# Rescheduling the last K/Q span and the V projections among the first score tiles, and moving the rounding of the gate and up weights from GpSimd to ScalarE

A Trainium2 kernel in raw Bass, reviewed for correctness before it was run.

## The reference

~~~python
import numpy as np
import jax
import jax.numpy as jnp
def _softmax(x, axis=-1):
    return jax.nn.softmax(x, axis=axis)
def _gelu(x):
    return jax.nn.gelu(x, approximate=True)
def _silu(x):
    return jax.nn.silu(x)
def _sigmoid(x):
    return jax.nn.sigmoid(x)
def _layernorm(x, axis=-1, eps=1e-05):
    m = jnp.mean(x, axis=axis, keepdims=True)
    v = jnp.var(x, axis=axis, keepdims=True)
    return (x - m) / jnp.sqrt(v + eps)
def _scatter_add(tgt, idx, src, axis=0):
    return tgt.at[idx].add(src)
def _segment_sum(src, seg, n):
    return jax.ops.segment_sum(src, seg, n)
kernel_name = 'mk_xattn_ffn_d1_seqx_r8_f5868a'
def setup_inputs(seed: int=0):
    np.random.seed(seed)
    _w = jnp.asarray
    def _rec_inputs():
        import jax
        import jax.numpy as jnp
        _rk = jax.random.key(seed)
        x = -0.0002928 + 1 * jax.random.normal(jax.random.fold_in(_rk, 1), (4, 256, 128), jnp.float32)
        _lenS = 256 - jax.random.randint(jax.random.fold_in(_rk, 7), (4,), 0, max(1, 256 // 4) + 1, jnp.int32)
        _lenS2 = 256 - jax.random.randint(jax.random.fold_in(_rk, 8), (4,), 0, max(1, 256 // 4) + 1, jnp.int32)
        _ctx_1024P = jax.random.normal(jax.random.fold_in(_rk, 11), (4, 16, 128), jnp.float32)
        _ctx_1024c = jax.random.dirichlet(jax.random.fold_in(_rk, 511), 0.3 * jnp.ones((16,), jnp.float32), (4, 256))
        _ctx_1024t = jnp.einsum('bsk,bkd->bsd', _ctx_1024c, _ctx_1024P)
        _ctx_1024t = _ctx_1024t * jax.lax.rsqrt(jnp.mean(jnp.square(_ctx_1024t)) + 1e-12) * 0.953939
        ctx_1024 = -1.39393e-06 + 0.999914 * (_ctx_1024t + 0.3 * jax.random.normal(jax.random.fold_in(_rk, 611), (4, 256, 128), jnp.float32))
        _validS = jnp.arange(256)[None, :] < _lenS[:, None]
        _validS2 = jnp.arange(256)[None, :] < _lenS2[:, None]
        _causal = jnp.tril(jnp.ones((256, 256), dtype=bool))
        mask_BxSxS2_ik0 = jnp.where(jnp.broadcast_to(_validS2[:, None, :], (4, 256, 256)), 0, 1).astype(jnp.int32)
        return (x, ctx_1024, mask_BxSxS2_ik0)
    x, ctx_1024, mask_BxSxS2_ik0 = _rec_inputs()
    def _L0_xattn_setup():
        import jax, jax.numpy as jnp
        import numpy as np
        D_MODEL = 128
        NUM_HEADS = 16
        D_K = D_MODEL // NUM_HEADS
        BATCH = 2
        SEQ = 256
        key = jax.random.key(seed)
        k = jax.random.split(key, 8)
        query = jax.random.normal(k[0], (BATCH, SEQ, D_MODEL), dtype=jnp.float32)
        key_t = jax.random.normal(k[1], (BATCH, SEQ, D_MODEL), dtype=jnp.float32)
        value = jax.random.normal(k[2], (BATCH, SEQ, D_MODEL), dtype=jnp.float32)
        mask = jnp.broadcast_to(jnp.tril(jnp.ones((SEQ, SEQ), dtype=jnp.int32)), (BATCH, SEQ, SEQ))
        scale = 1.0 / np.sqrt(D_MODEL)
        w_q = jax.random.normal(k[3], (D_MODEL, D_MODEL), dtype=jnp.float32) * scale
        w_k = jax.random.normal(k[4], (D_MODEL, D_MODEL), dtype=jnp.float32) * scale
        w_v = jax.random.normal(k[5], (D_MODEL, D_MODEL), dtype=jnp.float32) * scale
        w_o = jax.random.normal(k[6], (D_MODEL, D_MODEL), dtype=jnp.float32) * scale
        b_o = jnp.zeros((D_MODEL,), dtype=jnp.float32)
        return {'query': query, 'key': key_t, 'value': value, 'mask': mask, 'w_q': w_q, 'w_k': w_k, 'w_v': w_v, 'w_o': w_o, 'b_o': b_o}
    _L0_xattn_all = _L0_xattn_setup()
    _L0_xattn_in = {k: v for k, v in _L0_xattn_all.items() if k in ('w_q', 'w_k', 'w_v', 'w_o', 'b_o')}
    del _L0_xattn_all
    def _L0_ffn_setup():
        import jax, jax.numpy as jnp
        import numpy as np
        N_EXPERTS = 32
        TOP_K = 8
        N_GROUP = 4
        TOPK_GROUP = 2
        ROUTED_SCALING = 2.5
        def _gate(x, gate_w, gate_bias):
            T, E = (x.shape[0], gate_w.shape[0])
            logits = jnp.einsum('th,eh->te', x, gate_w)
            scores = jax.nn.sigmoid(logits)
            scores_choice = scores + gate_bias[None, :]
            grp = scores_choice.reshape(T, N_GROUP, E // N_GROUP)
            top2, _ = jax.lax.top_k(grp, 2)
            group_scores = top2.sum(-1)
            _, grp_idx = jax.lax.top_k(group_scores, TOPK_GROUP)
            group_mask = jax.nn.one_hot(grp_idx, N_GROUP, dtype=scores.dtype).sum(1)
            expert_mask = jnp.repeat(group_mask, E // N_GROUP, axis=1)
            masked = jnp.where(expert_mask > 0, scores_choice, 0.0)
            _, topk_idx = jax.lax.top_k(masked, TOP_K)
            topk_w = jnp.take_along_axis(scores, topk_idx, axis=1)
            topk_w = topk_w / (topk_w.sum(-1, keepdims=True) + 1e-20)
            topk_w = topk_w * ROUTED_SCALING
            return (topk_idx, topk_w)
        def _mlp(x, wg, wu, wd):
            return jnp.einsum('...i,hi->...h', jax.nn.silu(jnp.einsum('...h,ih->...i', x, wg)) * jnp.einsum('...h,ih->...i', x, wu), wd)
        key = jax.random.key(seed)
        ks = jax.random.split(key, 9)
        B, S, H, I = (2, 64, 128, 64)
        w = 0.02
        return {'hidden_states': jax.random.normal(ks[0], (B, S, H), jnp.float32), 'gate_w': jax.random.normal(ks[1], (N_EXPERTS, H), jnp.float32) * w, 'gate_bias': jax.random.normal(ks[2], (N_EXPERTS,), jnp.float32) * w, 'expert_gate': jax.random.normal(ks[3], (N_EXPERTS, I, H), jnp.float32) * w, 'expert_up': jax.random.normal(ks[4], (N_EXPERTS, I, H), jnp.float32) * w, 'expert_down': jax.random.normal(ks[5], (N_EXPERTS, H, I), jnp.float32) * w, 'shared_gate': jax.random.normal(ks[6], (2 * I, H), jnp.float32) * w, 'shared_up': jax.random.normal(ks[7], (2 * I, H), jnp.float32) * w, 'shared_down': jax.random.normal(ks[8], (H, 2 * I), jnp.float32) * w}
    _L0_ffn_all = _L0_ffn_setup()
    _L0_ffn_in = {k: v for k, v in _L0_ffn_all.items() if k in ('gate_w', 'gate_bias', 'expert_gate', 'expert_up', 'expert_down', 'shared_gate', 'shared_up', 'shared_down')}
    del _L0_ffn_all
    return {'x': x, 'ctx_1024': ctx_1024, 'mask_BxSxS2_ik0': mask_BxSxS2_ik0, 'L0_xattn_w_q': _L0_xattn_in['w_q'], 'L0_xattn_w_k': _L0_xattn_in['w_k'], 'L0_xattn_w_v': _L0_xattn_in['w_v'], 'L0_xattn_w_o': _L0_xattn_in['w_o'], 'L0_xattn_b_o': _L0_xattn_in['b_o'], 'L0_ffn_gate_w': _L0_ffn_in['gate_w'], 'L0_ffn_gate_bias': _L0_ffn_in['gate_bias'], 'L0_ffn_expert_gate': _L0_ffn_in['expert_gate'], 'L0_ffn_expert_up': _L0_ffn_in['expert_up'], 'L0_ffn_expert_down': _L0_ffn_in['expert_down'], 'L0_ffn_shared_gate': _L0_ffn_in['shared_gate'], 'L0_ffn_shared_up': _L0_ffn_in['shared_up'], 'L0_ffn_shared_down': _L0_ffn_in['shared_down']}
def reference(x, ctx_1024, mask_BxSxS2_ik0, L0_xattn_w_q, L0_xattn_w_k, L0_xattn_w_v, L0_xattn_w_o, L0_xattn_b_o, L0_ffn_gate_w, L0_ffn_gate_bias, L0_ffn_expert_gate, L0_ffn_expert_up, L0_ffn_expert_down, L0_ffn_shared_gate, L0_ffn_shared_up, L0_ffn_shared_down):
    import jax
    import jax.numpy as jnp
    def _L0_xattn_ref(query, key, value, mask, w_q, w_k, w_v, w_o, b_o):
        import jax, jax.numpy as jnp
        import numpy as np
        D_MODEL = 128
        NUM_HEADS = 16
        D_K = D_MODEL // NUM_HEADS
        BATCH = 2
        SEQ = 256
        b, s, _ = query.shape
        def split_heads(x):
            return x.reshape(b, s, NUM_HEADS, D_K).transpose(0, 2, 1, 3)
        Q = split_heads(query @ w_q.T)
        K = split_heads(key @ w_k.T)
        V = split_heads(value @ w_v.T)
        scores = jnp.einsum('bhqd,bhkd->bhqk', Q, K) / jnp.sqrt(jnp.asarray(D_K, dtype=Q.dtype))
        scores = jnp.where(mask[:, None, :, :] == 0, -1000000000.0, scores)
        attn = jax.nn.softmax(scores, axis=-1)
        out = jnp.einsum('bhqk,bhkd->bhqd', attn, V)
        out = out.transpose(0, 2, 1, 3).reshape(b, s, D_MODEL)
        return out @ w_o.T + b_o
    def _L0_ffn_ref(hidden_states, gate_w, gate_bias, expert_gate, expert_up, expert_down, shared_gate, shared_up, shared_down):
        import jax, jax.numpy as jnp
        import numpy as np
        N_EXPERTS = 32
        TOP_K = 8
        N_GROUP = 4
        TOPK_GROUP = 2
        ROUTED_SCALING = 2.5
        def _gate(x, gate_w, gate_bias):
            T, E = (x.shape[0], gate_w.shape[0])
            logits = jnp.einsum('th,eh->te', x, gate_w)
            scores = jax.nn.sigmoid(logits)
            scores_choice = scores + gate_bias[None, :]
            grp = scores_choice.reshape(T, N_GROUP, E // N_GROUP)
            top2, _ = jax.lax.top_k(grp, 2)
            group_scores = top2.sum(-1)
            _, grp_idx = jax.lax.top_k(group_scores, TOPK_GROUP)
            group_mask = jax.nn.one_hot(grp_idx, N_GROUP, dtype=scores.dtype).sum(1)
            expert_mask = jnp.repeat(group_mask, E // N_GROUP, axis=1)
            masked = jnp.where(expert_mask > 0, scores_choice, 0.0)
            _, topk_idx = jax.lax.top_k(masked, TOP_K)
            topk_w = jnp.take_along_axis(scores, topk_idx, axis=1)
            topk_w = topk_w / (topk_w.sum(-1, keepdims=True) + 1e-20)
            topk_w = topk_w * ROUTED_SCALING
            return (topk_idx, topk_w)
        def _mlp(x, wg, wu, wd):
            return jnp.einsum('...i,hi->...h', jax.nn.silu(jnp.einsum('...h,ih->...i', x, wg)) * jnp.einsum('...h,ih->...i', x, wu), wd)
        orig_shape = hidden_states.shape
        H = orig_shape[-1]
        residuals = hidden_states
        x = hidden_states.reshape(-1, H)
        topk_idx, topk_w = _gate(x, gate_w, gate_bias)
        g = jnp.einsum('th,eih->eti', x, expert_gate)
        u = jnp.einsum('th,eih->eti', x, expert_up)
        outs = jnp.einsum('eti,ehi->eth', jax.nn.silu(g) * u, expert_down)
        outs_t = jnp.transpose(outs, (1, 0, 2))
        gathered = jnp.take_along_axis(outs_t, topk_idx[:, :, None], axis=1)
        final = (gathered * topk_w[:, :, None]).sum(1)
        shared = _mlp(residuals, shared_gate, shared_up, shared_down)
        return final.reshape(orig_shape) + shared
    x = x + _L0_xattn_ref(_layernorm(x, axis=-1), ctx_1024, ctx_1024, mask_BxSxS2_ik0, L0_xattn_w_q, L0_xattn_w_k, L0_xattn_w_v, L0_xattn_w_o, L0_xattn_b_o)
    x = x + _L0_ffn_ref(_layernorm(x, axis=-1), L0_ffn_gate_w, L0_ffn_gate_bias, L0_ffn_expert_gate, L0_ffn_expert_up, L0_ffn_expert_down, L0_ffn_shared_gate, L0_ffn_shared_up, L0_ffn_shared_down)
    return x
_drawn_inputs = setup_inputs
def setup_inputs(seed=0):
    import zlib
    import numpy as np
    out = dict(_drawn_inputs(seed))
    spreads = {'L0_xattn_b_o': (0.0, 0.1)}
    factors = {'L0_ffn_gate_w': 8.0,
     'L0_ffn_gate_bias': 8.0,
     'L0_ffn_expert_gate': 8.0,
     'L0_ffn_expert_up': 8.0,
     'L0_ffn_expert_down': 8.0,
     'L0_ffn_shared_gate': 8.0,
     'L0_ffn_shared_up': 8.0,
     'L0_ffn_shared_down': 8.0}
    for name, (base, spread) in spreads.items():
        noise = np.random.default_rng([zlib.crc32(name.encode()), seed]).standard_normal(out[name].shape)
        drawn = base * np.exp(spread * noise) if base else spread * noise
        out[name] = jnp.asarray(drawn.astype(out[name].dtype))
    for name, factor in factors.items():
        out[name] = (out[name] * factor).astype(out[name].dtype)
    return out
~~~

## The kernel before

This version passed the check below.

Parts that the change does not touch are left out, as marked.

~~~python
from contextlib import ExitStack
import numpy as np
import concourse.bass as bass
from concourse import mybir
F32 = mybir.dt.float32
F32R = mybir.dt.float32r
BF16 = mybir.dt.bfloat16
I32 = mybir.dt.int32
ALU = mybir.AluOpType
ACT = mybir.ActivationFunctionType
AX = mybir.AxisListType
P = 128
B, S, D = 4, 256, 128
H, DK = 16, 8
T = B * S
NC = T // P
QC = S // P
PAIRS = H // 2
PARTS = 3
BLOCKS = 6
STACK = BLOCKS * DK
STACKM = STACK + PARTS
HALFP = P // 2
VW = 32
E, I = 32, 64
NG, GE = 4, 8
TOPK = 8
FF = E * I + 2 * I
NI = FF // P
HALF = T // 2
HC = HALF // P
MASKED = -float(2**30)
QSCALE = float(1.0 / np.sqrt(np.float32(DK)))
EPS = 1e-5
ROUTED_SCALING = 2.5
FILL = -3.0e38
TAKEN = 3.0e38
AHEAD = 12
SPANS = [(0, S), (S, S), (2 * S, 2 * S)]
def build(nc, x, ctxT, wqT, wkT, wvT, woT, bo, maskq, maskT, gwT, gbias, wgT, wuT, wdT,
          ident, identb, sel, ones, qk_dram, m_dram, outT):
    with ExitStack() as ctx:
        def sb(name, shape, dt):
            return ctx.enter_context(nc.sbuf_tensor(name, shape, dt))
        def psum(name, shape, dt=F32):
            return ctx.enter_context(nc.psum_tensor(name, shape, dt))
        def sem(name):
            return ctx.enter_context(nc.semaphore(name))
# ... lines 49 to 71 left out
        xnT = sb("xnT", [P, T], F32)
        qp = sb("qp", [P, PARTS, T], BF16)
        kp = sb("kp", [P, PARTS, T], BF16)
        rest_q = sb("rest_q", [P, HALF], F32)
        rest_k = sb("rest_k", [P, HALF], F32)
        stack = sb("stack", [P, PAIRS, 2, T], BF16)
        vs = sb("vs", [P, NC, H, VW], F32)
        top = sb("top", [P, B, QC, H], F32)
# ... lines 80 to 98 left out
        gb_sb = sb("gb_sb", [P, E], F32)
        w_sb = sb("w_sb", [P, FF], F32)
        wgh = sb("wgh", [P, FF], F32R)
        wgl = sb("wgl", [P, FF], F32R)
        wuh = sb("wuh", [P, FF], F32R)
        wul = sb("wul", [P, FF], F32R)
        m_flat = m_sb[:, :, :, :, :].rearrange("p a b c k -> p (a b c k)")
        wd_sb = m_flat[:, 0:FF].bitcast(F32).rearrange("p (c d) -> p c d", d=D)
# ... lines 107 to 136 left out
        d_xrest, d_ctxrest = sem("loaded_x_rest"), sem("loaded_ctx_rest")
        d_x, d_wq, d_wk, d_wv, d_wo = (sem(f"loaded_{n}") for n in ("x", "wq", "wk", "wv", "wo"))
        d_ctx, d_id, d_idb, d_bo = (sem(f"loaded_{n}") for n in ("ctx", "ident", "identb", "bo"))
        d_mq = [sem(f"loaded_maskq{b}") for b in range(B)]
        d_mt = [sem(f"loaded_maskT{b}") for b in range(B)]
        d_gw, d_gb, d_wg, d_wu, d_wd, d_sel, d_ones = (sem(f"loaded_{n}") for n in ("gw", "gb", "wg", "wu", "wd", "sel", "ones"))
        q_out = [sem(f"q_parts_in_dram{i}") for i in range(len(SPANS))]
        k_out = [sem(f"k_parts_in_dram{i}") for i in range(len(SPANS))]
        stack_in = [sem(f"stacks_loaded{i}") for i in range(len(SPANS))]
        m_out = [sem(f"maxima_in_dram{b}") for b in range(B)]
        m_in = [sem(f"maxima_loaded{b}") for b in range(B)]
# ... lines 148 to 152 left out
        rstd_ready = sem("rstd_ready")
        xn_ready = sem("xn_ready")
        xnT_ps = sem("xnT_ps")
        xnT_ready = sem("xnT_ready")
        k_ps, q_ps = sem("k_ps"), sem("q_ps")
        k_high, q_high = sem("k_high"), sem("q_high")
        k_rest, q_rest = sem("k_rest"), sem("q_rest")
        k_low, q_low = sem("k_low"), sem("q_low")
        v_ps = sem("v_ps")
        v_ready = sem("v_ready")
        dve_step = sem("dve_step")
        s_ready = sem("s_ready")
        top_ready = sem("top_ready")
        ntop_ready = sem("ntop_ready")
        ntopT_ready = sem("ntopT_ready")
        t_ready = sem("t_ready")
        p_ready = sem("p_ready")
        pv_done = sem("pv_done")
        oT_ready = sem("oT_ready")
        m_written = sem("m_written")
        m_read = sem("m_read")
        o_ready = sem("o_ready")
        onT_ready = sem("onT_ready")
        x1_ready = sem("x1_ready")
        var2_ready = sem("var2_ready")
        rstd2_ready = sem("rstd2_ready")
        xn2_ready = sem("xn2_ready")
        xh_ready, xl_ready = sem("xh_ready"), sem("xl_ready")
        w_split = sem("w_split")
        gw_split = sem("gw_split")
        eneg_ready = sem("eneg_ready")
        wparts_ready = sem("wparts_ready")
        wT_ready = sem("wT_ready")
        g_ready, u_ready, wb_ready = sem("g_ready"), sem("u_ready"), sem("wb_ready")
        gate_ready = sem("gate_ready")
        gu_ready = sem("gu_ready")
        hid_ready = sem("hid_ready")
        down_done = sem("down_done")
        yT_ready = sem("yT_ready")
        stored = sem("stored")
        uses = [("xnT", 0), ("xnT", 1), ("ntop", 0), ("xnT", 2)]
        for b in range(B):
            if b == B - 1:
                uses += [("eneg", 0)]
            if b >= 1:
                uses += [("o", b - 1, 1), ("on", b - 1), ("proj", b - 1)]
            if b + 1 < B:
                uses += [("ntop", b + 1)]
            if b >= 1:
                uses += [("xn2T", b - 1), ("logit", b - 1)]
            uses += [("o", b, 0)]
        uses += [("wT", 0), ("o", B - 1, 1), ("on", B - 1), ("proj", B - 1), ("xn2T", B - 1), ("logit", B - 1),
                 ("eneg", 1), ("wT", 1)]
        def use(*key):
            return uses.index(tuple(key))
        pair_col = [(b, p) for b in range(B) for p in range(PAIRS)]
        NP = len(pair_col)
        def span_of(b):
# ... lines 211 to 213 left out
        def _(sp):
# ... lines 215 to 221 left out
            sp.dma_start(x_sb[:, QC:NC, :], xv[:, QC:NC, :]).then_inc(d_xrest, 16)
            def to_dram(which, parts, i, part, count, block, times, out):
                t0, n = SPANS[i]
                src = parts[:, part:part + count, t0:t0 + n]
                if times > 1:
                    src = src.broadcast_to([P, times, n])
                sp.dma_start(qk_dram[block:block + count * times, :, which, t0:t0 + n].rearrange("c r t -> r c t"),
                             src).then_inc(out, 16)
            def k_to_dram(i):
                sp.wait_ge(k_low, i + 1)
                for block, count in ((0, 3), (3, 2), (5, 1)):
                    to_dram(1, kp, i, 0, count, block, 1, k_out[i])
            def q_to_dram(i):
                sp.wait_ge(q_high, 2 * i + 1)
                to_dram(0, qp, i, 0, 1, 0, 3, q_out[i])
                sp.wait_ge(q_high, 2 * i + 2)
                to_dram(0, qp, i, 1, 1, 3, 2, q_out[i])
                sp.wait_ge(q_low, i + 1)
                to_dram(0, qp, i, 2, 1, 5, 1, q_out[i])
            def stacks_back(i):
                t0, n = SPANS[i]
                sp.wait_ge(k_out[i], 48)
                sp.wait_ge(q_out[i], 48)
                src = qk_dram.rearrange("c (d j p) w t -> j (c d) (p w) t", d=DK, j=2)
                for j in range(2):
                    sp.dma_start(stack[HALFP * j:HALFP * j + STACK, :, :, t0:t0 + n].rearrange("r p w t -> r (p w) t"),
                                 src[j, :, :, t0:t0 + n]).then_inc(stack_in[i], 16)
            k_to_dram(0)
            sp.dma_start(ctxT_sb[:, S:T], ctxT[:, S:T]).then_inc(d_ctxrest, 16)
# ... lines 251 to 253 left out
            sp.dma_start(idb_sb[:, :], identb).then_inc(d_idb, 16)
            sp.dma_start(wv_sb[:, :], wvT).then_inc(d_wv, 16)
            k_to_dram(1)
            q_to_dram(1)
# ... lines 258 to 273 left out
            sp.wait_ge(stored, 32)
        @block.gpsimd
        def _(pool):
            nc.gpsimd.memset(minus_half[:, :], -0.5).then_inc(pool_set, 1)
            pool.wait_ge(pool_set, 1)
            for n, (a, e) in enumerate(((0, QC), (QC, NC))):
                pool.wait_ge(var_ready, n + 1)
                nc.gpsimd.tensor_tensor(rstd[:, a:e], vareps[:, a:e], minus_half[:, a:e], ALU.pow).then_inc(rstd_ready, 1)
            nc.gpsimd.memset(vs[:, :, :, DK:DK + 1], 1.0)
            nc.gpsimd.memset(vs[:, :, :, DK + 1:VW], 0.0)
            nc.gpsimd.memset(gscore[:, :, NG:10], FILL)
            nc.gpsimd.memset(gtake[:, :, 2:8], FILL).then_inc(pool_set, 1)
            pool.wait_ge(stack_in[0], 32)
            for b in range(2, B):
                pool.dma_start(mq_sb[:, b, :, :], maskq[b].rearrange("(c p) k -> p c k", p=P)).then_inc(d_mq[b], 16)
            for b in range(B):
                pool.dma_start(mt_sb[:, b, :, :], maskT[b].rearrange("(c p) k -> p c k", p=P)).then_inc(d_mt[b], 16)
            for j in range(2):
                pool.dma_start(stack[HALFP * j + STACK:HALFP * j + STACKM, :, 1, :],
                               ones.rearrange("c (p t) -> c p t", p=PAIRS)).then_inc(d_ones, 16)
            for b in range(B):
                pool.wait_ge(d_mt[b], 16)
                nc.gpsimd.tensor_scalar(biast[:, b, :, :], mt_sb[:, b, :, :], 0.0, MASKED,
                                        ALU.is_equal, ALU.mult).then_inc(biast_ready, 1)
            pool.dma_start(bo_sb[:, :], bo.partition_broadcast(P)).then_inc(d_bo, 16)
            pool.dma_start(wo_sb[:, :], woT).then_inc(d_wo, 16)
            pool.dma_start(gw_sb[:, :], gwT).then_inc(d_gw, 16)
            pool.dma_start(gb_sb[:, :], gbias.partition_broadcast(P)).then_inc(d_gb, 16)
            pool.wait_ge(d_bo, 16)
            pool.wait_ge(xn_ready, NC)
            for c in range(NC):
                last = nc.gpsimd.tensor_tensor(xb_sb[:, c, :], x_sb[:, c, :], bo_sb[:, :], ALU.add)
            last.then_inc(bo_added, 1)
            pool.wait_ge(stack_in[len(SPANS) - 1], 32)
            pool.dma_start(w_sb[:, :], wgT).then_inc(d_wg, 16)
            pool.wait_ge(biasq_ready, B)
            pool.wait_ge(biast_ready, B)
            pool.dma_start(wd_sb[:, :, :], wdT.rearrange("(c p) d -> p c d", p=P)).then_inc(d_wd, 16)
            pool.dma_start(sel_sb, sel).then_inc(d_sel, 16)
            pool.wait_ge(d_gw, 16)
            nc.gpsimd.tensor_copy(gwh[:, :], gw_sb[:, :]).then_inc(gw_split, 1)
            pool.wait_ge(gw_split, 1)
            nc.gpsimd.tensor_tensor(gwl[:, :], gw_sb[:, :], gwh[:, :].bitcast(F32), ALU.subtract).then_inc(gw_split, 1)
            n = 0
            for loaded, hi, lo in ((d_wg, wgh, wgl), (d_wu, wuh, wul)):
                pool.wait_ge(loaded, 16)
                nc.gpsimd.tensor_copy(hi[:, :], w_sb[:, :]).then_inc(w_split, 1)
                n += 1
                pool.wait_ge(w_split, n)
                nc.gpsimd.tensor_tensor(lo[:, :], w_sb[:, :], hi[:, :].bitcast(F32), ALU.subtract).then_inc(w_split, 1)
                n += 1
                if loaded is d_wg:
                    pool.wait_ge(w_split, n)
                    pool.dma_start(w_sb[:, :], wuT).then_inc(d_wu, 16)
            for b in range(B):
                pool.wait_ge(var2_ready, b + 1)
                cs = slice(QC * b, QC * b + QC)
                nc.gpsimd.tensor_tensor(rstd2[:, cs], vareps2[:, cs], minus_half[:, cs], ALU.pow).then_inc(rstd2_ready, 1)
        @block.tensor
        def _(pe):
            def m_use(*key):
                n = use(*key)
                if n:
                    pe.wait_ge(m_read, n)
            def k_proj(i):
                t0, n = SPANS[i]
                if i:
                    pe.wait_ge(d_ctxrest, 16)
                    pe.wait_ge(k_rest, i)
                nc.tensor.matmul(t_ps[:, 0, 0:n], wk_sb[:, :], ctxT_sb[:, t0:t0 + n],
                                 start=True, stop=True).then_inc(k_ps, 1)
            def x_transposes(i):
                t0, n = SPANS[i]
                m_use("xnT", i)
                pe.wait_ge(xn_ready, (t0 + n) // P)
                for c in range(n // P):
                    last = nc.tensor.transpose(m_ps[:, c * P:(c + 1) * P], xn[:, t0 // P + c, :], id_sb[:, :])
                last.then_inc(m_written, 1)
            def q_proj(i):
                t0, n = SPANS[i]
                pe.wait_ge(xnT_ready, i + 1)
                if i:
                    pe.wait_ge(q_rest, i)
                nc.tensor.matmul(t_ps[:, 1, 0:n], wq_sb[:, :], xnT[:, t0:t0 + n],
                                 start=True, stop=True).then_inc(q_ps, 1)
            def v_proj(i):
                if i:
                    pe.wait_ge(v_ready, i)
                for c in range(4):
                    last = nc.tensor.matmul(o_ps[:, c * P:(c + 1) * P],
                                            ctxT_sb[:, (4 * i + c) * P:(4 * i + c + 1) * P], wv_sb[:, :],
                                            start=True, stop=True)
                last.then_inc(v_ps, 1)
            def scores(n):
                b, p = pair_col[n]
                t0 = b * S
                r = 2 * (n % 2)
                if n >= 2:
                    pe.wait_ge(top_ready, n - 1)
                if p == 0:
                    pe.wait_ge(biasq_ready, b + 1)
                    pe.wait_ge(stack_in[span_of(b)], 32)
                for j in range(2):
                    nc.tensor.matmul(s_ps[:, r + j, :], idb_sb[:, :], biasq[:, b, :, :],
                                     start=True, stop=False, skip_group_check=True)
                for c in range(QC):
                    for j in range(2):
                        rows = slice(HALFP * j, HALFP * j + STACK)
                        last = nc.tensor.matmul(s_ps[:, r + j, c * S:(c + 1) * S],
                                                stack[rows, p, 0, t0 + c * P:t0 + (c + 1) * P],
                                                stack[rows, p, 1, t0:t0 + S],
                                                start=False, stop=True, skip_group_check=True)
                last.then_inc(s_ready, 1)
            def scores_t(n):
                b, p = pair_col[n]
                t0 = b * S
                if n == 0:
                    pe.wait_ge(k_rest, len(SPANS))
                    pe.wait_ge(q_rest, len(SPANS))
                    pe.wait_ge(d_ones, 32)
                if p == 0:
                    pe.wait_ge(biast_ready, b + 1)
                    pe.wait_ge(m_in[b], 32)
                for j in range(2):
# ... lines 398 to 402 left out
                    for c in range(QC):
                        last = nc.tensor.matmul(t_ps[:, j, c * S:(c + 1) * S],
                                                stack[rows, p, 1, t0 + c * P:t0 + (c + 1) * P],
                                                stack[rows, p, 0, t0:t0 + S],
                                                start=False, stop=True, skip_group_check=True)
                    last.then_inc(t_ready, 1)
            def pv(q):
                b, g = divmod(q, 4)
                pe.wait_ge(p_ready, 4 * q + 4)
                if q == 0:
                    pe.wait_ge(v_ready, 2)
                    pe.wait_ge(pool_set, 2)
                if q >= 2 and q % 2 == 0:
# ... lines 416 to 476 left out
            def w_transpose(f):
                m_use("wT", f)
                pe.wait_ge(wparts_ready, f + 1)
                for c in range(HC):
                    last = nc.tensor.transpose(m_psb[0:PARTS * E, c * P:(c + 1) * P],
                                               wparts[:, HC * f + c, :, :], idb_sb[:, :])
                last.then_inc(m_written, 1)
            def y_bank(f):
                return o_ps if f == 0 else m_ps
            def residual(f):
                if f == 0:
                    pe.wait_ge(oT_ready, 2 * B)
                else:
                    m_use("wT", 1)
                    pe.wait_ge(m_read, use("wT", 1) + 1)
                pe.wait_ge(x1_ready, 2 * f + 2)
                for c in range(HC):
                    nc.tensor.matmul(y_bank(f)[:, c * P:(c + 1) * P], x1[:, HC * f + c, :], id_sb[:, :],
                                     start=(c == 0), stop=False, skip_group_check=True)
            def gate_up(f, i):
                k = f * NI + i
                t = slice(f * HALF, (f + 1) * HALF)
                w = slice(i * P, (i + 1) * P)
                if i == 0:
                    pe.wait_ge(xl_ready, 2 * f + 2)
                if k == 0:
                    pe.wait_ge(top_ready, NP)
                    pe.wait_ge(p_ready, 2 * NP)
                    pe.wait_ge(w_split, 4)
                    pe.wait_ge(d_sel, 16)
                for r, (hi, lo, ready, free) in enumerate(((wgh, wgl, g_ready, gate_ready),
                                                           (wuh, wul, u_ready, gu_ready))):
                    if k >= 2:
                        pe.wait_ge(free, k - 1)
                    out = s_ps[:, 2 * r + k % 2, :]
                    nc.tensor.matmul(out, hi[:, w], xh[:, t], start=True, stop=False)
                    nc.tensor.matmul(out, hi[:, w], xl[:, t], start=False, stop=False)
                    nc.tensor.matmul(out, lo[:, w], xh[:, t], start=False, stop=True).then_inc(ready, 1)
                if i < NI - 1:
                    if i == 0:
                        pe.wait_ge(wT_ready, f + 1)
                    if k >= 2:
                        pe.wait_ge(hid_ready, k - 1)
                    nc.tensor.matmul(t_ps[:, k % 2, :], sel_sb[:, w], wT[:, t],
                                     start=True, stop=True).then_inc(wb_ready, 1)
            def down(f, i):
                k = f * NI + i
                pe.wait_ge(hid_ready, k + 1)
                if k == 0:
                    pe.wait_ge(d_wd, 16)
                nc.tensor.matmul(y_bank(f)[:, :], wd_sb[:, i, :], hid[:, k % 3, :],
                                 start=False, stop=(i == NI - 1), skip_group_check=True).then_inc(down_done, 1)
            pe.wait_ge(d_wk, 16)
            pe.wait_ge(d_ctx, 16)
            k_proj(0)
            pe.wait_ge(d_id, 16)
            x_transposes(0)
            pe.wait_ge(d_wq, 16)
            q_proj(0)
            k_proj(1)
            x_transposes(1)
            q_proj(1)
            pe.wait_ge(d_wv, 16)
            v_proj(0)
            k_proj(2)
            pe.wait_ge(d_idb, 16)
            for n in range(AHEAD):
                scores(n)
                if n == 3:
                    v_proj(1)
                if n == PAIRS:
                    ntop_transpose(0)
                if n == PAIRS + 1:
                    x_transposes(2)
                if n == PAIRS + 2:
                    q_proj(2)
            for n in range(NP):
                b, p = pair_col[n]
                if n + AHEAD < NP:
                    scores(n + AHEAD)
                scores_t(n)
                if n >= 2 and n % 2 == 0:
                    pv(n // 2 - 1)
                if (b, p) == (B - 1, 0):
                    eneg_transpose(0)
                if b >= 1 and p == 1:
                    o_transpose(b - 1, 1)
                if b >= 1 and p == 2:
                    on_transpose(b - 1)
                if b >= 1 and p == 3:
                    out_proj(b - 1)
                if p == 4 and b + 1 < B:
                    ntop_transpose(b + 1)
                if b >= 1 and p == 5:
                    xn2_transpose(b - 1)
                if b >= 1 and p == 6:
                    logits(b - 1)
                if p == 7:
                    o_transpose(b, 0)
            w_transpose(0)
            pv(NP // 2 - 1)
            residual(0)
            steps = {1: lambda: o_transpose(B - 1, 1), 3: lambda: on_transpose(B - 1), 4: lambda: out_proj(B - 1),
                     6: lambda: xn2_transpose(B - 1), 8: lambda: logits(B - 1), 9: lambda: eneg_transpose(1),
                     15: lambda: w_transpose(1)}
            for f in range(2):
                if f == 1:
                    residual(1)
                for i in range(NI + 1):
                    if i < NI:
                        gate_up(f, i)
                    if i >= 1:
                        down(f, i - 1)
                    if f == 0 and i in steps:
                        steps[i]()
        @block.scalar
        def _(act):
            def high_mid(i, ps, bank, parts, high, rest_ready, rest, scale):
                t0, n = SPANS[i]
                act.wait_ge(ps, i + 1)
                nc.scalar.activation(parts[:, 0, t0:t0 + n], t_ps[:, bank, 0:n], ACT.Copy, scale=scale).then_inc(high, 1)
                act.wait_ge(rest_ready, i + 1)
                nc.scalar.activation(parts[:, 1, t0:t0 + n], rest[:, 0:n], ACT.Copy).then_inc(high, 1)
            def v_copy(i):
                act.wait_ge(v_ps, i + 1)
                nc.scalar.activation(vs[:, 4 * i:4 * i + 4, :, 0:DK],
                                     o_ps[:, :].rearrange("p (c h d) -> p c h d", c=4, d=DK),
                                     ACT.Copy).then_inc(v_ready, 1)
            def xnT_copy(i):
                t0, n = SPANS[i]
                act.wait_ge(m_written, use("xnT", i) + 1)
                nc.scalar.activation(xnT[:, t0:t0 + n], m_ps[:, 0:n], ACT.Copy).then_inc(m_read, 1)
                act.wait_ge(m_read, use("xnT", i) + 1)
                act.sem_inc(xnT_ready, 1)
            def ntopT_copy(b):
                act.wait_ge(m_written, use("ntop", b) + 1)
                if b >= 2:
                    act.wait_ge(m_out[b - 2], 16)
                nc.scalar.activation(ntopT[:, b % 2, :], m_psb[0:PARTS * H, 0:S], ACT.Copy).then_inc(m_read, 1)
                act.wait_ge(m_read, use("ntop", b) + 1)
                act.sem_inc(ntopT_ready, 1)
            def exp(n):
                if n >= 4:
                    act.wait_ge(pv_done, (n - 4) // 2 + 1)
                for j in range(2):
                    act.wait_ge(t_ready, 2 * n + j + 1)
                    nc.scalar.activation(prob[:, n % 4, j, :, :].rearrange("p c q -> p (c q)"), t_ps[:, j, :],
                                         ACT.Exp).then_inc(p_ready, 1)
            def oT_copy(h):
                act.wait_ge(pv_done, 2 * h + 2)
                if h >= 1:
                    act.wait_ge(m_written, use("o", (h - 1) // 2, (h - 1) % 2) + 1)
                nc.scalar.activation(oT[:, :, :].rearrange("p g q -> p (g q)"), o_ps[:, :], ACT.Copy).then_inc(oT_ready, 1)
            def onT_copy(b):
                act.wait_ge(m_written, use("on", b) + 1)
                nc.scalar.activation(onT[:, :], m_ps[:, 0:S], ACT.Copy).then_inc(m_read, 1)
                act.wait_ge(m_read, use("on", b) + 1)
                act.sem_inc(onT_ready, 1)
            def xh_copy(b):
                act.wait_ge(m_written, use("xn2T", b) + 1)
                nc.scalar.activation(xh[:, b * S:(b + 1) * S], m_ps[:, 0:S], ACT.Copy).then_inc(xh_ready, 1)
            def eneg_step(b):
                act.wait_ge(m_written, use("logit", b) + 1)
                nc.scalar.activation(eneg[:, b * S:(b + 1) * S], m_ps[0:E, 0:S], ACT.Exp, scale=-1.0).then_inc(m_read, 1)
                act.wait_ge(m_read, use("logit", b) + 1)
                act.sem_inc(eneg_ready, 1)
            def wT_copy(f):
                act.wait_ge(m_written, use("wT", f) + 1)
                nc.scalar.activation(wT[:, f * HALF:(f + 1) * HALF], m_psb[0:PARTS * E, 0:HALF], ACT.Copy).then_inc(m_read, 1)
                act.wait_ge(m_read, use("wT", f) + 1)
                act.sem_inc(wT_ready, 1)
            def silu(f, i):
                k = f * NI + i
                act.wait_ge(g_ready, k + 1)
                if k >= 3:
                    act.wait_ge(gu_ready, k - 2)
                nc.scalar.activation(gate[:, k % 3, :], s_ps[:, k % 2, :], ACT.Silu).then_inc(gate_ready, 1)
            def y_copy(f):
                act.wait_ge(down_done, (f + 1) * NI)
                bank = o_ps if f == 0 else m_ps
                nc.scalar.activation(yT[:, f * HALF:(f + 1) * HALF], bank[:, :], ACT.Copy).then_inc(yT_ready, 1)
            def k_parts(i):
                high_mid(i, k_ps, 0, kp, k_high, k_rest, rest_k, 1.0)
            def q_parts(i):
                high_mid(i, q_ps, 1, qp, q_high, q_rest, rest_q, QSCALE)
            for i in range(2):
                k_parts(i)
                xnT_copy(i)
                q_parts(i)
            v_copy(0)
            k_parts(2)
            v_copy(1)
            ntopT_copy(0)
            xnT_copy(2)
            q_parts(2)
            for n in range(NP):
                b, p = pair_col[n]
                exp(n)
                if n >= 4 and n % 4 == 0:
                    oT_copy(n // 4 - 1)
                if b >= 1 and p == 2:
                    onT_copy(b - 1)
                if p == 4 and b + 1 < B:
                    ntopT_copy(b + 1)
                if b >= 1 and p == 5:
                    xh_copy(b - 1)
                if b >= 1 and p == 6:
                    eneg_step(b - 1)
            wT_copy(0)
            oT_copy(NP // 4 - 1)
            steps = {3: lambda: onT_copy(B - 1), 6: lambda: xh_copy(B - 1), 8: lambda: eneg_step(B - 1),
                     15: lambda: wT_copy(1)}
            for f in range(2):
                for i in range(NI):
                    silu(f, i)
                    if f == 0 and i in steps:
                        steps[i]()
                y_copy(f)
        @block.vector
        def _(dve):
            chain = [0]
            def link(ins):
                chain[0] += 1
                ins.then_inc(dve_step, 1)
                dve.wait_ge(dve_step, chain[0])
            def bias_q(b):
                dve.wait_ge(d_mq[b], 16)
                nc.vector.tensor_scalar(biasq[:, b, :, :], mq_sb[:, b, :, :], 0.0, MASKED,
                                        ALU.is_equal, ALU.mult).then_inc(biasq_ready, 1)
# ... lines 706 to 718 left out
            def normalise(i):
                a, e = SPANS[i][0] // P, sum(SPANS[i]) // P
                dve.wait_ge(rstd_ready, min(i, 1) + 1)
                link(nc.vector.tensor_tensor(rs[:, a:e], rstd[:, a:e], any_key[:, a:e], ALU.mult))
                for c in range(a, e):
                    nc.vector.tensor_scalar(xn[:, c, :], x_sb[:, c, :], mean_var[:, c, 0:1], rs[:, c:c + 1],
                                            ALU.subtract, ALU.mult).then_inc(xn_ready, 1)
            def rest_step(i, bank, parts, high, rest_ready, rest, scale):
                t0, n = SPANS[i]
                dve.wait_ge(high, 2 * i + 1)
                nc.vector.scalar_tensor_tensor(out=rest[:, 0:n], in0=t_ps[:, bank, 0:n], scalar=scale,
                                               in1=parts[:, 0, t0:t0 + n], op0=ALU.mult,
                                               op1=ALU.subtract).then_inc(rest_ready, 1)
            def low_step(i, parts, high, rest_ready, rest, low):
                t0, n = SPANS[i]
                dve.wait_ge(high, 2 * i + 2)
                dve.wait_ge(rest_ready, i + 1)
                nc.vector.tensor_tensor(parts[:, 2, t0:t0 + n], rest[:, 0:n], parts[:, 1, t0:t0 + n],
                                        ALU.subtract).then_inc(low, 1)
            def row_max(n):
                b, p = pair_col[n]
                r = 2 * (n % 2)
# ... lines 741 to 744 left out
            def minus_top(b):
                dve.wait_ge(top_ready, PAIRS * (b + 1))
                if b >= 1:
                    dve.wait_ge(m_written, use("ntop", b - 1) + 1)
# ... lines 749 to 842 left out
            def hidden(f, i):
# ... lines 844 to 848 left out
                routed = i < NI - 1
                dst = gu[:, k % 2, :] if routed else hid[:, k % 3, :]
                nc.vector.tensor_tensor(dst, s_ps[:, 2 + k % 2, :], gate[:, k % 3, :], ALU.mult).then_inc(gu_ready, 1)
                dve.wait_ge(gu_ready, k + 1)
# ... lines 853 to 855 left out
                dve.wait_ge(wb_ready, f * (NI - 1) + i + 1)
                nc.vector.tensor_tensor(hid[:, k % 3, :], t_ps[:, k % 2, :], gu[:, k % 2, :], ALU.mult).then_inc(hid_ready, 1)
            def k_rest_step(i):
                rest_step(i, 0, kp, k_high, k_rest, rest_k, 1.0)
            def k_low_step(i):
                low_step(i, kp, k_high, k_rest, rest_k, k_low)
            def q_rest_step(i):
                rest_step(i, 1, qp, q_high, q_rest, rest_q, QSCALE)
            def q_low_step(i):
                low_step(i, qp, q_high, q_rest, rest_q, q_low)
            dve.wait_ge(d_x, 16)
            moments(0, QC, x_sb, stats, mean_var, vareps, var_ready)
            bias_q(0)
            keys_left(0)
            normalise(0)
            k_rest_step(0)
            k_low_step(0)
            dve.wait_ge(d_xrest, 16)
            moments(QC, NC, x_sb, stats, mean_var, vareps, var_ready)
            q_rest_step(0)
            q_low_step(0)
            bias_q(1)
            keys_left(1)
            normalise(1)
            k_rest_step(1)
            k_low_step(1)
            q_rest_step(1)
            q_low_step(1)
            k_rest_step(2)
            k_low_step(2)
            for n in range(PAIRS):
                row_max(n)
            minus_top(0)
            for b in range(2, B):
                bias_q(b)
                keys_left(b)
            normalise(2)
            row_max(PAIRS)
            row_max(PAIRS + 1)
            q_rest_step(2)
            row_max(PAIRS + 2)
            q_low_step(2)
            for n in range(PAIRS + 3, AHEAD):
                row_max(n)
            for n in range(NP):
                b, p = pair_col[n]
                if n + AHEAD < NP:
                    row_max(n + AHEAD)
                    if (n + AHEAD) % PAIRS == PAIRS - 1:
                        minus_top((n + AHEAD) // PAIRS)
                if b >= 1 and p == 1:
                    divide(b - 1, 1)
                if b >= 1 and p == 3:
                    x1_step(b - 1)
                if b >= 1 and p == 4:
                    normalise2(b - 1)
                if b >= 1 and p == 5:
                    xl_step(b - 1)
                if p == 7:
                    divide(b, 0)
                if (b, p) == (3, 0):
                    sigmoid_step(0)
                if (b, p) == (3, 1):
                    groups_step(0)
                if (b, p) == (3, 2):
                    experts_step(0)
                if (b, p) == (3, 5):
                    weights_step(0)
            steps = {2: lambda: divide(B - 1, 1), 4: lambda: x1_step(B - 1), 5: lambda: normalise2(B - 1),
                     7: lambda: xl_step(B - 1), 10: lambda: sigmoid_step(1), 11: lambda: groups_step(1),
                     12: lambda: experts_step(1), 13: lambda: weights_step(1)}
            for f in range(2):
# ... lines 928 to 931 left out
_OUT = "outT"
def kernel(**inputs):
# ... lines 934 to 938 left out
    def by_feature(w):
        return w.reshape(PAIRS, 2, DK, D).transpose(3, 2, 1, 0).reshape(D, D)
    select = np.zeros((PARTS, E, NI - 1, 2, I), bf)
    for i in range(NI - 1):
        for j in range(2):
            select[:, 2 * i + j, i, j, :] = 1
    arrays = {
# ... lines 946 to 962 left out
        "sel": select.reshape(PARTS * E, (NI - 1) * P),
        "ones": np.ones((PARTS, PAIRS * T), bf),
    }
    arrays = {f"in_{k}": np.ascontiguousarray(v) for k, v in arrays.items()}
    nc = bacc.Bacc("TRN2", target_bir_lowering=False, num_devices=1)
    args = [nc.dram_tensor(k, v.shape, mybir.dt.from_np(v.dtype), kind="ExternalInput").ap()
            for k, v in arrays.items()]
    scratch = [nc.dram_tensor("qk_blocks", [BLOCKS, P, 2, T], BF16, kind="Internal").ap(),
               nc.dram_tensor("maxima", [B, PARTS * H, S], BF16, kind="Internal").ap()]
    out = nc.dram_tensor(_OUT, [D, T], F32, kind="ExternalOutput").ap()
# ... lines 973 to 976 left out
~~~

## The change

The change lets the score pipeline start sooner. The third K projection and both V projections move behind the first ten or so score tiles, and the high and mid steps on ScalarE are split so other copies can run between them. The high halves of the gate and up weights are now rounded by ScalarE under a new semaphore `w_rounded`, and GpSimd keeps only the two subtractions and the reload of `w_sb`. VectorE's row maxima and rest/low steps are reordered to match.

~~~diff
--- before.py
+++ after.py
@@ -177,8 +177,9 @@
         var2_ready = sem("var2_ready")
         rstd2_ready = sem("rstd2_ready")
         xn2_ready = sem("xn2_ready")
         xh_ready, xl_ready = sem("xh_ready"), sem("xl_ready")
+        w_rounded = sem("w_rounded")
         w_split = sem("w_split")
         gw_split = sem("gw_split")
         eneg_ready = sem("eneg_ready")
         wparts_ready = sem("wparts_ready")
@@ -313,18 +314,13 @@
             pool.wait_ge(d_gw, 16)
             nc.gpsimd.tensor_copy(gwh[:, :], gw_sb[:, :]).then_inc(gw_split, 1)
             pool.wait_ge(gw_split, 1)
             nc.gpsimd.tensor_tensor(gwl[:, :], gw_sb[:, :], gwh[:, :].bitcast(F32), ALU.subtract).then_inc(gw_split, 1)
-            n = 0
-            for loaded, hi, lo in ((d_wg, wgh, wgl), (d_wu, wuh, wul)):
-                pool.wait_ge(loaded, 16)
-                nc.gpsimd.tensor_copy(hi[:, :], w_sb[:, :]).then_inc(w_split, 1)
-                n += 1
-                pool.wait_ge(w_split, n)
+            for r, (hi, lo) in enumerate(((wgh, wgl), (wuh, wul))):
+                pool.wait_ge(w_rounded, r + 1)
                 nc.gpsimd.tensor_tensor(lo[:, :], w_sb[:, :], hi[:, :].bitcast(F32), ALU.subtract).then_inc(w_split, 1)
-                n += 1
-                if loaded is d_wg:
-                    pool.wait_ge(w_split, n)
+                if r == 0:
+                    pool.wait_ge(w_split, 1)
                     pool.dma_start(w_sb[:, :], wuT).then_inc(d_wu, 16)
             for b in range(B):
                 pool.wait_ge(var2_ready, b + 1)
                 cs = slice(QC * b, QC * b + QC)
@@ -356,10 +352,9 @@
                     pe.wait_ge(q_rest, i)
                 nc.tensor.matmul(t_ps[:, 1, 0:n], wq_sb[:, :], xnT[:, t0:t0 + n],
                                  start=True, stop=True).then_inc(q_ps, 1)
             def v_proj(i):
-                if i:
-                    pe.wait_ge(v_ready, i)
+                pe.wait_ge(v_ready if i else d_wv, i if i else 16)
                 for c in range(4):
                     last = nc.tensor.matmul(o_ps[:, c * P:(c + 1) * P],
                                             ctxT_sb[:, (4 * i + c) * P:(4 * i + c + 1) * P], wv_sb[:, :],
                                             start=True, stop=True)
@@ -501,9 +496,9 @@
                     pe.wait_ge(xl_ready, 2 * f + 2)
                 if k == 0:
                     pe.wait_ge(top_ready, NP)
                     pe.wait_ge(p_ready, 2 * NP)
-                    pe.wait_ge(w_split, 4)
+                    pe.wait_ge(w_split, 2)
                     pe.wait_ge(d_sel, 16)
                 for r, (hi, lo, ready, free) in enumerate(((wgh, wgl, g_ready, gate_ready),
                                                            (wuh, wul, u_ready, gu_ready))):
                     if k >= 2:
@@ -535,22 +530,19 @@
             q_proj(0)
             k_proj(1)
             x_transposes(1)
             q_proj(1)
-            pe.wait_ge(d_wv, 16)
-            v_proj(0)
-            k_proj(2)
             pe.wait_ge(d_idb, 16)
             for n in range(AHEAD):
                 scores(n)
-                if n == 3:
-                    v_proj(1)
-                if n == PAIRS:
+                if n == PAIRS + 1:
+                    k_proj(2)
                     ntop_transpose(0)
-                if n == PAIRS + 1:
                     x_transposes(2)
                 if n == PAIRS + 2:
                     q_proj(2)
+                    v_proj(0)
+            v_proj(1)
             for n in range(NP):
                 b, p = pair_col[n]
                 if n + AHEAD < NP:
                     scores(n + AHEAD)
@@ -590,12 +582,14 @@
                     if f == 0 and i in steps:
                         steps[i]()
         @block.scalar
         def _(act):
-            def high_mid(i, ps, bank, parts, high, rest_ready, rest, scale):
+            def high_part(i, ps, bank, parts, high, scale):
                 t0, n = SPANS[i]
                 act.wait_ge(ps, i + 1)
                 nc.scalar.activation(parts[:, 0, t0:t0 + n], t_ps[:, bank, 0:n], ACT.Copy, scale=scale).then_inc(high, 1)
+            def mid_part(i, parts, high, rest_ready, rest):
+                t0, n = SPANS[i]
                 act.wait_ge(rest_ready, i + 1)
                 nc.scalar.activation(parts[:, 1, t0:t0 + n], rest[:, 0:n], ACT.Copy).then_inc(high, 1)
             def v_copy(i):
                 act.wait_ge(v_ps, i + 1)
@@ -644,8 +638,11 @@
                 act.wait_ge(m_written, use("wT", f) + 1)
                 nc.scalar.activation(wT[:, f * HALF:(f + 1) * HALF], m_psb[0:PARTS * E, 0:HALF], ACT.Copy).then_inc(m_read, 1)
                 act.wait_ge(m_read, use("wT", f) + 1)
                 act.sem_inc(wT_ready, 1)
+            def w_high(r):
+                act.wait_ge((d_wg, d_wu)[r], 16)
+                nc.scalar.activation((wgh, wuh)[r][:, :], w_sb[:, :], ACT.Copy).then_inc(w_rounded, 1)
             def silu(f, i):
                 k = f * NI + i
                 act.wait_ge(g_ready, k + 1)
                 if k >= 3:
@@ -654,27 +651,38 @@
             def y_copy(f):
                 act.wait_ge(down_done, (f + 1) * NI)
                 bank = o_ps if f == 0 else m_ps
                 nc.scalar.activation(yT[:, f * HALF:(f + 1) * HALF], bank[:, :], ACT.Copy).then_inc(yT_ready, 1)
-            def k_parts(i):
-                high_mid(i, k_ps, 0, kp, k_high, k_rest, rest_k, 1.0)
-            def q_parts(i):
-                high_mid(i, q_ps, 1, qp, q_high, q_rest, rest_q, QSCALE)
+            def k_high_part(i):
+                high_part(i, k_ps, 0, kp, k_high, 1.0)
+            def k_mid_part(i):
+                mid_part(i, kp, k_high, k_rest, rest_k)
+            def q_high_part(i):
+                high_part(i, q_ps, 1, qp, q_high, QSCALE)
+            def q_mid_part(i):
+                mid_part(i, qp, q_high, q_rest, rest_q)
             for i in range(2):
-                k_parts(i)
+                k_high_part(i)
+                k_mid_part(i)
                 xnT_copy(i)
-                q_parts(i)
+                q_high_part(i)
+                q_mid_part(i)
+            k_high_part(2)
+            ntopT_copy(0)
+            k_mid_part(2)
+            xnT_copy(2)
+            q_high_part(2)
             v_copy(0)
-            k_parts(2)
+            q_mid_part(2)
             v_copy(1)
-            ntopT_copy(0)
-            xnT_copy(2)
-            q_parts(2)
+            w_high(0)
             for n in range(NP):
                 b, p = pair_col[n]
                 exp(n)
                 if n >= 4 and n % 4 == 0:
                     oT_copy(n // 4 - 1)
+                if n == 6:
+                    w_high(1)
                 if b >= 1 and p == 2:
                     onT_copy(b - 1)
                 if p == 4 and b + 1 < B:
                     ntopT_copy(b + 1)
@@ -880,24 +888,23 @@
             k_rest_step(1)
             k_low_step(1)
             q_rest_step(1)
             q_low_step(1)
-            k_rest_step(2)
-            k_low_step(2)
             for n in range(PAIRS):
                 row_max(n)
             minus_top(0)
+            row_max(PAIRS)
+            k_rest_step(2)
             for b in range(2, B):
                 bias_q(b)
                 keys_left(b)
             normalise(2)
-            row_max(PAIRS)
             row_max(PAIRS + 1)
+            k_low_step(2)
+            row_max(PAIRS + 2)
             q_rest_step(2)
-            row_max(PAIRS + 2)
+            row_max(PAIRS + 3)
             q_low_step(2)
-            for n in range(PAIRS + 3, AHEAD):
-                row_max(n)
             for n in range(NP):
                 b, p = pair_col[n]
                 if n + AHEAD < NP:
                     row_max(n + AHEAD)
~~~

## The check

The check is the build for the chip, then a run in the instruction-level simulator with its race detector on. The run must end, and the outputs must be finite and agree with the reference within bounds. The ways it can end:

A. it passes
B. a data race: two accesses to the same memory (SBUF, PSUM or DRAM) that nothing orders, a PSUM bank conflict among them
C. a semaphore race: a wait that different increments can meet, or an increment or clear that is not ordered with a wait and can change what the wait sees
D. deadlock or hang: instructions wait on each other for ever, whether the build finds the cycle, the simulator stops, or the run times out
E. NaN or inf turns up in an output or on the way
F. wrong values: finite, but they differ from the reference by more than the check allows
G. a read of memory that was never written or still holds another tile's data, or an access out of bounds
H. the build refuses the kernel: no space, an operand or instruction that the hardware rules do not allow, or a check of the builder such as low-precision accumulation
I. the chip stops the program with an error

## The review, before the run

The main risk is a cyclic wait, since four in-order streams were reordered against each other.

**Span 2 order.**
- PE runs `scores(9)`, `k_proj(2)`, `ntop_transpose(0)`, `x_transposes(2)`, `scores(10)`, `q_proj(2)`, `v_proj(0)`, `scores(11)`, `v_proj(1)`.
- `scores(9)` needs `top_ready` 8, which `row_max(0..7)` gives. `k_proj(2)` needs `k_rest` 2, already reached.
- ACT's `k_high_part(2)` then raises `k_high` to 5, and `ntopT_copy(0)` raises `m_read` to 3. That is the value `x_transposes(2)` needs (use index 3).
- `x_transposes(2)` also needs `xn_ready` 8. DVE reaches `normalise(2)` after `row_max(8)`, whose tile PE has already issued, and after `k_rest_step(2)`, which needs only `k_high` 5.
- `k_mid_part(2)` follows `k_rest` 3. `k_low_step(2)` then sees `k_high` 6.
- `scores(10)` needs `top_ready` 9, given by `row_max(8)`. `scores(11)` needs 10, given by `row_max(9)`.
- `q_rest_step(2)` waits for `q_high` 5. `q_proj(2)` is issued before `scores(11)`, so `row_max(11)` after it is reachable.
- ACT's `v_copy(0)` stands before `q_mid_part(2)` and needs `v_proj(0)`, which waits only on `d_wv`.

No cycle appears. Each `row_max` from 0 to 11 runs exactly once and in order.

**PSUM.**
- `t_ps` bank 0 is rewritten by `k_proj(2)` after `k_rest` 2. Bank 1 is rewritten by `q_proj(2)` after `q_rest` 2. DVE's rest step itself waits for ACT's high read, so both readers are covered.
- `scores_t(0)` still waits for both counters at 3.
- `o_ps`: `v_proj(1)` waits for `v_ready` 1, and `pv(0)` for 2.
- `m_ps`: the `uses` order (`ntop` 0, then `xnT` 2) matches both PE and ACT.

**rest_k and rest_q.** `low_step(1)` waits for the mid copy and precedes `rest_step(2)` on DVE, as before.

**Weights.**
- `w_high(0)` waits for `d_wg`. ACT's `w_rounded` then releases GpSimd's subtraction.
- `pool.wait_ge(w_split, 1)` holds the reload of `w_sb` until that subtraction ends, and ACT's read is ordered through `w_rounded`.
- `w_high(1)` waits for `d_wu`, and the second subtraction needs `w_rounded` 2.
- `w_split` now totals 2, equal to `pe.wait_ge(w_split, 2)`. PE's reads of `wgh`/`wuh` are ordered through ACT, GpSimd and `w_split`.

**New blocking on ACT.**
- `w_high(0)` stands before `exp(0)`, and `d_wg` needs `stack_in[2]`. That needs `k_low` 3 and `q_low` 3, both reached before any exponential.
- Could SP put a batch-1 maxima transfer before `stacks_back(2)`? The passing version excludes it: PE needed `stack_in[2]` for `scores(16)` before `ntop_transpose(1)`.
- `w_high(1)` after `exp(6)` depends only on GpSimd work with no later ACT input. GpSimd's `var2_ready` loop comes afterwards.

**Numerics and build.**
- An ACT Copy also produces `xh`, the other split's high half, so this is an established route. The subtraction still forms the exact remainder of whatever was stored.
- Removed helpers have no remaining visible callers, and the change adds only one semaphore.

**Least trusted place.** It is the unseen part of the SP stream after `q_to_dram(1)`. `k_low` 3 used to come before `row_max(0)`; it now comes after `row_max(9)`, which needs `stack_in[1]`. If SP runs `k_to_dram(2)` before `stacks_back(1)`, the kernel hangs. The natural order puts `stacks_back(1)` directly after `q_to_dram(1)`, and then the wait is satisfiable. Aliases in the omitted allocations are a smaller doubt.

Chances: A 87%, B 3%, C 1%, D 6%, E 0.5%, F 1%, G 0.5%, H 1%, I 0%.
Forecast: A

## The result

The version passed the check.

## Which parts matter

Each of these was run through the same check:

- the change without its part at lines 360 to 541 (from `if i:`) of the kernel before: failed with a data race ("PsumBankConflict: PSUM bank conflict (core 0): PE WRITE(t_ps) and the earlier Activation READ(t_ps) both use PSUM bank 4, partitions 0-31, and nothing orders them: the earlier instruction is Activation instruction #11 and engine PE is only synchronized with Activation instructions through #10. Two engines may not access one 2048-byte PSUM bank within the same 32-partition quadrant at the same time, reads included and whether or not their bytes overlap (here partitions 0-127 on Activation and 0-127 on PE): the bank is one single-ported RAM per partition a")

## Why

**`t_ps` bank 0: the place a run decides.** Two engines read the third K projection from it: ScalarE in `k_high_part(2)` and VectorE in `k_rest_step(2)`.
- `k_proj(2)` waits on `pe.wait_ge(k_rest, i)` with i = 2, so span 1's readers have finished.
- The next writer is `scores_t(0)`, behind `pe.wait_ge(k_rest, len(SPANS))`. VectorE raises `k_rest` to 3 only after `dve.wait_ge(high, 2 * i + 1)`, that is `k_high` 5, so ScalarE's read is ordered too.

**The run with a part left out.** By the hunk headers, the part's last line, 541, is the old early `k_proj(2)`, and the added call under `if n == PAIRS + 1:` lies below it. On that reading, PE issues `k_proj(2)` twice.
- The second call waits for `k_rest` 2 again, which is already met. Nothing makes it wait for the read of the first result.
- ScalarE's activations, counted from 1 without the `sem_inc` steps, are five per trip of `for i in range(2)`. The tenth is `q_mid_part(1)` and the eleventh is `k_high_part(2)`.
- `scores(8)` waits for `stack_in[1]`. SP reaches that through `q_low` 2, hence `q_high` 4, the tenth activation.
- The message agrees: PE "is only synchronized with Activation instructions through #10", and the earlier read is #11. Removing the early call is therefore something the move needs.

**The order between the streams.** PE runs `k_proj(2)`, `ntop_transpose(0)`, `x_transposes(2)`, `scores(10)`, `q_proj(2)`, `v_proj(0)`, `scores(11)`, `v_proj(1)`.
- ScalarE follows the same order of producers. `v_copy(0)` before `q_mid_part(2)` needs only `v_proj(0)`, which waits on `d_wv`.
- `q_low_step(2)` needs `q_high` 6 from `q_mid_part(2)`, which needs `q_rest` 3. `q_rest_step(2)` stands before `row_max(11)`.
- Had `k_low_step(2)` stayed ahead of `row_max(0)`, it would wait for `k_high` 6, behind `ntopT_copy(0)` on ScalarE. That copy needs `minus_top(0)`, later on VectorE: a cycle. Not run.

**`w_high(0)` ahead of `exp(0)`.** It waits for `d_wg`. GpSimd issues that load after `pool.wait_ge(stack_in[len(SPANS) - 1], 32)`, which needs `q_low` 3 and so `q_mid_part(2)`. That step stands earlier on ScalarE; placed after `w_high(0)`, it would close a cycle. Not run.

**`w_sb` and the weight halves.** The reload follows `pool.wait_ge(w_split, 1)`. The subtraction behind that count followed `pool.wait_ge(w_rounded, r + 1)`, so both readers of the first weights are done. There are now two increments of `w_split`, matching `pe.wait_ge(w_split, 2)`. A wait for 4 would never be met; no run isolates this.

**`o_ps` and `m_ps`.** `v_proj(1)` waits for `v_ready` 1 and `pv(0)` for 2. `x_transposes(2)` waits for `m_read` 3, its index in `uses`.

**Not settled.** The message does not name the ScalarE instruction, so its identity rests on the count above. Whether the left-out part also restored the wait for 4, whose line falls in its range, is not shown. The SP stream and the allocations lie partly in left-out lines; the pass covers them only as a whole.

## On a chip

The high halves of the gate and up weights are now written by ScalarE as float32r, and the pass shows only that the simulator's rounding there keeps the result within bounds. Whether silicon rounds that ScalarE write in the same way rests on nothing shown.

## The review in hindsight

The forecast was right. The step that decided it was the four-stream trace of span 2, together with "`scores_t(0)` still waits for both counters at 3". That wait guards the bank on which the run with a part left out then failed, though on the count above that run failed at an earlier write, the second `k_proj(2)`.

One gap remains. The review says bank 0 "is rewritten by `k_proj(2)` after `k_rest` 2", but not that this guard suffices only because `k_proj(2)` is issued once. It counted `row_max` as running exactly once and did not make the same count for the moved projections. The diff shows it: the early `v_proj(0)` and `k_proj(2)` are deleted where the later calls are added.

The doubt about SP was sound reasoning: `k_to_dram(2)` ahead of `stacks_back(1)` would hang. The pass shows that the left-out lines do not do that.

## What to carry to other kernels

When a call that writes a PSUM bank is moved, check that the old call is gone. A guard counted by trip index, such as `pe.wait_ge(k_rest, i)`, is already met when the same trip is issued again, so it gives a second write no protection against the reads of the first. Then follow the next writer's wait back to every reading engine: the simulator reports the unordered pair, and the Trainium skill's "PSUM — Partial Sum Buffer" page says the chip does not arbitrate such an overlap but raises an error and can return wrong data.
